# Layer-1 ranking and placement moved into the layer-0 edge sort, with the Vector engine's sort and message waits regrouped

A Trainium2 kernel in raw Bass, reviewed for correctness before it was run.

## The reference

~~~python
import numpy as np
import jax
import jax.numpy as jnp
def _softmax(x, axis=-1):
    return jax.nn.softmax(x, axis=axis)
def _gelu(x):
    return jax.nn.gelu(x, approximate=True)
def _silu(x):
    return jax.nn.silu(x)
def _sigmoid(x):
    return jax.nn.sigmoid(x)
def _layernorm(x, axis=-1, eps=1e-05):
    m = jnp.mean(x, axis=axis, keepdims=True)
    v = jnp.var(x, axis=axis, keepdims=True)
    return (x - m) / jnp.sqrt(v + eps)
def _scatter_add(tgt, idx, src, axis=0):
    return tgt.at[idx].add(src)
def _segment_sum(src, seg, n):
    return jax.ops.segment_sum(src, seg, n)
kernel_name = 'mk_gnn_preln_d2_gnn_r32_4285ae'
def setup_inputs(seed: int=0):
    np.random.seed(seed)
    _w = jnp.asarray
    def _rec_inputs():
        import jax
        import jax.numpy as jnp
        _gk = jax.random.key(seed)
        x = -0.0002117 + 1 * jax.random.normal(jax.random.fold_in(_gk, 1), (3125, 256), jnp.float32)
        src = jax.random.randint(jax.random.fold_in(_gk, 2), (50000,), 0, 3125, jnp.int32)
        dst = jnp.minimum((3125 * jax.random.uniform(jax.random.fold_in(_gk, 3), (50000,)) ** 2.0).astype(jnp.int32), 99999)
        _o = jnp.argsort(dst, stable=True)
        src = src[_o]
        dst = dst[_o]
        edge_type_8 = jax.random.randint(jax.random.fold_in(_gk, 13), (50000,), 0, 8, jnp.int32)
        edge_weight = jax.random.uniform(jax.random.fold_in(_gk, 14), (50000,), jnp.float32, 0.0, 1)
        return (x, src, dst, edge_type_8, edge_weight)
    x, src, dst, edge_type_8, edge_weight = _rec_inputs()
    def _L0_gnn_setup():
        import jax, jax.numpy as jnp
        import numpy as np
        N_NODES = 3125
        N_EDGES = 100000
        D_IN = 256
        D_OUT = 256
        key = jax.random.key(seed)
        k1, k2, k3, k4, k5, k6 = jax.random.split(key, 6)
        x = jax.random.normal(k1, (N_NODES, D_IN), dtype=jnp.float32)
        edge_src = jax.random.randint(k2, (N_EDGES,), 0, N_NODES, dtype=jnp.int32)
        edge_dst = jax.random.randint(k3, (N_EDGES,), 0, N_NODES, dtype=jnp.int32)
        edge_weight = jax.random.uniform(k4, (N_EDGES,), dtype=jnp.float32)
        weight = jax.random.normal(k5, (D_IN, D_OUT), dtype=jnp.float32) * 0.02
        bias = jax.random.uniform(k6, (D_OUT,), dtype=jnp.float32)
        return {'x': x, 'edge_src': edge_src, 'edge_dst': edge_dst, 'edge_weight': edge_weight, 'weight': weight, 'bias': bias}
    _L0_gnn_all = _L0_gnn_setup()
    _L0_gnn_in = {k: v for k, v in _L0_gnn_all.items() if k in ('weight', 'bias')}
    del _L0_gnn_all
    def _L1_gnn_setup():
        import jax, jax.numpy as jnp
        import numpy as np
        N_NODES = 50000
        N_EDGES = 25000
        D_IN = 256
        D_OUT = 256
        N_REL = 8
        key = jax.random.key(seed)
        k_x, k_ei, k_et, k_w = jax.random.split(key, 4)
        x = jax.random.normal(k_x, (N_NODES, D_IN), dtype=jnp.float32)
        edge_index = jax.random.randint(k_ei, (2, N_EDGES), 0, N_NODES, dtype=jnp.int32)
        edge_type = jax.random.randint(k_et, (N_EDGES,), 0, N_REL, dtype=jnp.int32)
        limit = float(np.sqrt(6.0 / (D_IN + D_OUT)))
        weight = jax.random.uniform(k_w, (N_REL, D_IN, D_OUT), dtype=jnp.float32, minval=-limit, maxval=limit)
        bias = jnp.zeros((D_OUT,), dtype=jnp.float32)
        return {'x': x, 'edge_index': edge_index, 'edge_type': edge_type, 'weight': weight, 'bias': bias}
    _L1_gnn_all = _L1_gnn_setup()
    _L1_gnn_in = {k: v for k, v in _L1_gnn_all.items() if k in ('weight', 'bias')}
    del _L1_gnn_all
    return {'x': x, 'src': src, 'dst': dst, 'edge_type_8': edge_type_8, 'edge_weight': edge_weight, 'L0_gnn_weight': _L0_gnn_in['weight'], 'L0_gnn_bias': _L0_gnn_in['bias'], 'L1_gnn_weight': _L1_gnn_in['weight'], 'L1_gnn_bias': _L1_gnn_in['bias']}
def reference(x, src, dst, edge_type_8, edge_weight, L0_gnn_weight, L0_gnn_bias, L1_gnn_weight, L1_gnn_bias):
    import jax
    import jax.numpy as jnp
    def _L0_gnn_ref(x, edge_src, edge_dst, edge_weight, weight, bias):
        import jax, jax.numpy as jnp
        import numpy as np
        N_NODES = 3125
        N_EDGES = 100000
        D_IN = 256
        D_OUT = 256
        support = x @ weight
        msgs = support[edge_src] * edge_weight[:, None]
        out = jax.ops.segment_sum(msgs, edge_dst, num_segments=N_NODES)
        return out + bias
    def _L1_gnn_ref(x, edge_index, edge_type, weight, bias):
        import jax, jax.numpy as jnp
        import numpy as np
        N_NODES = 50000
        N_EDGES = 25000
        D_IN = 256
        D_OUT = 256
        N_REL = 8
        num_nodes = x.shape[0]
        row, col = (edge_index[0], edge_index[1])
        xt = jnp.einsum('ni,rio->rno', x, weight)
        messages = xt[edge_type, col]
        out = jax.ops.segment_sum(messages, row, num_segments=num_nodes)
        return jax.nn.relu(out + bias)
    edge_index = jnp.stack([src, dst])
    h = jnp.maximum(_layernorm(x, axis=-1), 0.0)
    x = x + _L0_gnn_ref(h, src, dst, edge_weight, L0_gnn_weight, L0_gnn_bias)
    h = jnp.maximum(_layernorm(x, axis=-1), 0.0)
    x = x + _L1_gnn_ref(h, edge_index, edge_type_8, L1_gnn_weight, L1_gnn_bias)
    return x
_drawn_inputs = setup_inputs
def setup_inputs(seed=0):
    import zlib
    import numpy as np
    out = dict(_drawn_inputs(seed))
    spreads = {'L1_gnn_bias': (0.0, 0.466)}
    factors = {}
    for name, (base, spread) in spreads.items():
        noise = np.random.default_rng([zlib.crc32(name.encode()), seed]).standard_normal(out[name].shape)
        drawn = base * np.exp(spread * noise) if base else spread * noise
        out[name] = jnp.asarray(drawn.astype(out[name].dtype))
    for name, factor in factors.items():
        out[name] = (out[name] * factor).astype(out[name].dtype)
    return out
~~~

## The kernel before

This version passed the check below.

~~~python
import concourse.bass as bass
from concourse import mybir
from contextlib import ExitStack
def gnn_kernel(nc, x, src, dst, etype, ew, w0, b0, w1, b1, out):
    f32, i32 = mybir.dt.float32, mybir.dt.int32
    bf16, f16 = mybir.dt.bfloat16, mybir.dt.float16
    ALU = mybir.AluOpType
    ACT = mybir.ActivationFunctionType
    AX = mybir.AxisListType
    ds = bass.ds
    P = 128
    N, D = x.shape
    E = src.shape[0]
    R = w1.shape[0]
    KC = D // P
    NB = -(-N // P)
    NFULL = N // P
    NREST = N - NFULL * P
    NP = NB * P
    EP = 125
    EC = E // EP
    T = -(-E // P) + NB
    U = 16
    AHEAD = 8
    TI = T // U
    CI = EC // U
    assert EP * EC == E and TI * U == T and CI * U == EC and CI == NB and TI == CI + 1
    TU = 5
    assert NB % TU == 0 and D == KC * P and P == 128
    SR = 8
    G = 4
    EC0 = EC // 2
    U0 = EC0 // NB
    assert U0 * NB == EC0 and U0 == 2 * G
    LAG = 4
    FR = 2
    RF = 4
    NSF = (5, 2)
    EPS = 1e-5
    KEY_LOW = 16
    table0 = nc.dram_tensor("table0", [NP, D], f32, kind="Internal").ap()
    table1 = nc.dram_tensor("table1", [R * NP, D], f32, kind="Internal").ap()
    tables = (table0, table1)
    scattered = nc.dram_tensor("scattered", [P * T, 2], f32, kind="Internal").ap()
    ctx = ExitStack()
    with ctx:
        def sb(name, shape, dt=f32):
            return ctx.enter_context(nc.sbuf_tensor(name, shape, dt))
        def sem(name):
            return ctx.enter_context(nc.semaphore(name))
        iota_p = sb("iota_p", [P, P])
        iota_g16 = sb("iota_g16", [P, P, G], f16)
        iota_t16 = sb("iota_t16", [P, T], f16)
        part = sb("part", [P, 1])
        ident = sb("ident", [P, P])
        before = sb("before", [P, P])
        upto = sb("upto", [NB, NB])
        ones = sb("ones", [P, P])
        zeros16 = sb("zeros16", [P, T], bf16)
        bias0 = sb("bias0", [P, D])
        bias1 = sb("bias1", [P, D])
        w0_sb = sb("w0_sb", [P, KC, D])
        x_sb = sb("x_sb", [P, NB, D])
        x1_sb = sb("x1_sb", [P, NB, D])
        agg1 = x_sb
        st_sum = sb("st_sum", [P, NB])
        st_sq = sb("st_sq", [P, NB])
        st_mean = sb("st_mean", [P, NB])
        st_std = sb("st_std", [P, NB])
        rstd = sb("rstd", [P, NB])
        shift = sb("shift", [P, NB])
        bn6 = sb("bn6", [P, NB, 6])
        eps_t = sb("eps_t", [P, 1])
        h_ring = sb("h_ring", [P, TU, D])
        hT_ring = sb("hT_ring", [P, TU, KC, P])
        src_i = sb("src_i", [EP, EC], i32)
        dst_i = sb("dst_i", [EP, EC], i32)
        type_i = sb("type_i", [EP, EC], i32)
        ew_f = sb("ew_f", [EP, EC])
        ew16 = [sb(f"ew16_{i}", [EP, EC], bf16) for i in range(3)]
        tmp_i = sb("tmp_i", [EP, EC], i32)
        tmp_f = sb("tmp_f", [EP, EC])
        row_f = sb("row_f", [EP, EC])
        bucket = sb("bucket", [EP, EC], f16)
        key_lo = sb("key_lo", [EP, EC])
        hi16 = [sb(f"hi16_{i}", [EP, EC], f16) for i in range(2)]
        lo16 = [sb(f"lo16_{i}", [EP, EC], f16) for i in range(2)]
        pos_t = [sb(f"pos_t{i}", [EP, EC]) for i in range(2)]
        pos_p = [sb(f"pos_p{i}", [EP, EC], f16) for i in range(2)]
        mask_mem = sb("mask_mem", [P, NB * EC], bf16)
        mask = mask_mem[0:EP, :].rearrange("p (b c) -> p b c", b=NB)
        w1_sb = mask_mem[:, 0:2 * KC * R * D].bitcast(f32).rearrange("p (k r d) -> p k r d", k=KC, r=R)
        scan = sb("scan", [P, P * 80])
        scan3 = scan[0:EP, 0:NB * EC].rearrange("p (b c) -> p b c", b=NB)
        stage1 = scan[:, 0:TU * R * D].rearrange("p (u r d) -> p u r d", u=TU, r=R)
        row_tot = sb("row_tot", [EP, NB])
        tot_i = sb("tot_i", [P, NB], i32)
        tiles_f = sb("tiles_f", [P, NB])
        tile_end = sb("tile_end", [P, NB])
        offs = sb("offs", [P, NB])
        col_i = sb("col_i", [NB, 1], i32)
        col_f = sb("col_f", [NB, 1])
        col_end = sb("col_end", [NB, 1])
        ended = h_ring[0:NB, 1:TU, :].rearrange("p u d -> p (u d)")[:, 0:T]
        tile_off = [sb(f"tile_off{i}", [1, T], i32) for i in range(2)]
        oh_t = sb("oh_t", [EP, SR, T], bf16)
        oh_p = sb("oh_p", [EP, FR, P, G], f16)
        idx = [sb(f"idx{i}", [P, T], i32) for i in range(2)]
        local = [sb(f"local{i}", [P, T]) for i in range(2)]
        ew_s = sb("ew_s", [P, T])
        idx_ring = sb("idx_ring", [P, U], i32)
        rows = sb("rows", [P, U, D])
        oh_f = [sb(f"oh_f{k}", [EP, FR, P, G], f16)[:, :, :, :] for k in range(2)] + [
            rows[0:EP, 2 * k:2 * k + 2, :].bitcast(bf16).rearrange("p (r u) d -> p r (u d)", r=FR)
            .rearrange("p r (m g) -> p r m g", g=G) for k in range(3)]
        back = rows[:, 8:12, :].rearrange("p u d -> p (u d)")[:, 0:2 * T].rearrange("p (t k) -> p t k", k=2)
        spare = hT_ring[0:EP, 1:TU, :, :].rearrange("p u k m -> p (u k m)")
        pay = spare[:, 0:2 * EC0].rearrange("p (c k) -> p c k", k=2)
        place = spare[:, 2 * EC0:3 * EC0].bitcast(i32)
        pay_ring = sb("pay_ring", [EP, U0, 2])
        place_ring = sb("place_ring", [EP, U0], i32)
        oh_m = sb("oh_m", [P, U, P])
        free0 = oh_m[:, :, :].rearrange("p u m -> p (u m)")
        scratch = (free0, scan)
        bank = [ctx.enter_context(nc.psum_tensor(f"bank{i}", [P, 512], f32)) for i in range(8)]
        def transposed(u):
            return bank[(0, 1, 2, 5, 6)[u]][:, 0:D].rearrange("p (k n) -> p k n", k=KC)
        def table_bank(g):
            return bank[3 + g % 2]
        RANK = bank[7]
        def message_bank(u):
            return bank[2 + u // 2 % 4][:, u % 2 * D:(u % 2 + 1) * D]
        RING = 8
        G1 = R // 2
        assert G1 == 4
        s_const = sem("s_const")
        s_ident = sem("s_ident")
        s_edges = sem("s_edges")
        s_x = sem("s_x")
        s_w = sem("s_w")
        s_bias = sem("s_bias")
        s_dve = sem("s_dve")
        s_act = sem("s_act")
        s_mask = sem("s_mask")
        s_scan = sem("s_scan")
        s_rowtot = [sem(f"s_rowtot{i}") for i in range(2)]
        s_total = [sem(f"s_total{i}") for i in range(2)]
        s_colend = [sem(f"s_colend{i}") for i in range(2)]
        s_colcum = [sem(f"s_colcum{i}") for i in range(2)]
        s_ended = [sem(f"s_ended{i}") for i in range(2)]
        s_tilerow = [sem(f"s_tilerow{i}") for i in range(2)]
        s_ohp = sem("s_ohp")
        s_sortready = sem("s_sortready")
        s_sortfree = sem("s_sortfree")
        s_sorted = [sem(f"s_sorted{i}") for i in range(2)]
        s_decoded = [sem(f"s_decoded{i}") for i in range(2)]
        s_stats = [sem(f"s_stats{i}") for i in range(2)]
        s_std = [sem(f"s_std{i}") for i in range(2)]
        s_norm = [sem(f"s_norm{i}") for i in range(2)]
        s_h = [sem(f"s_h{i}") for i in range(2)]
        s_tp = [sem(f"s_tp{i}") for i in range(2)]
        s_hT = [sem(f"s_hT{i}") for i in range(2)]
        s_mm = [sem(f"s_mm{i}") for i in range(2)]
        s_staged = [sem(f"s_staged{i}") for i in range(2)]
        s_stored0 = sem("s_stored0")
        s_stored1 = [sem(f"s_stored1_{u}") for u in range(TU)]
        s_bankfree = [sem(f"s_bankfree{i}") for i in range(2)]
        s_agg = [sem(f"s_agg{i}") for i in range(2)]
        s_idx = sem("s_idx")
        s_gather = [sem(f"s_gather{u}") for u in range(U)]
        s_ohm = sem("s_ohm")
        s_ohw = sem("s_ohw")
        s_msg = sem("s_msg")
        s_acc = sem("s_acc")
        s_final = sem("s_final")
        s_out = sem("s_out")
        s_place = sem("s_place")
        s_zero = sem("s_zero")
        s_zeroed = sem("s_zeroed")
        s_pay = sem("s_pay")
        s_payring = sem("s_payring")
        s_scat = [sem(f"s_scat{u}") for u in range(U0)]
        s_back = sem("s_back")
        block = ctx.enter_context(nc.Block())
        @block.sync
        def _(sp):
            def edges(a):
                return a.rearrange("(p c) -> p c", p=EP)
            sp.dma_start(dst_i[:, :], edges(dst)).then_inc(s_edges, 16)
            sp.dma_start(src_i[:, :], edges(src)).then_inc(s_edges, 16)
            sp.dma_start(type_i[:, :], edges(etype)).then_inc(s_edges, 16)
            sp.dma_start(ew_f[:, :], edges(ew)).then_inc(s_edges, 16)
            sp.wait_ge(s_zero, 1)
            sp.dma_start(scattered.rearrange("(p a t) k -> p a (t k)", p=P, a=4),
                         zeros16[:, :].bitcast(f32).rearrange("p (a t) -> p a t", a=1)
                         .broadcast_to([P, 4, T // 2])).then_inc(s_zeroed, 16)
            sp.wait_ge(s_const, 2)
            sp.dma_start(x_sb[0:NREST, NFULL, :], x[NFULL * P:N, :]).then_inc(s_x, 16)
            sp.dma_start(x_sb[:, 0:NFULL, :],
                         x[0:NFULL * P, :].rearrange("(b p) d -> p b d", p=P)).then_inc(s_x, 16)
            sp.dma_start(w0_sb[:, :, :], w0.rearrange("(k p) d -> p k d", p=P)).then_inc(s_w, 16)
            sp.dma_start(bias0[:, :], b0.partition_broadcast(P)).then_inc(s_bias, 16)
            sp.dma_start(bias1[:, :], b1.partition_broadcast(P)).then_inc(s_bias, 16)
            with sp.Fori(0, NB) as b:
                sp.wait_ge(s_staged[0], b + 1)
                sp.dma_start(table0[ds(b * P, P), :], x1_sb[:, ds(b, 1), :]).then_inc(s_stored0, 16)
            for u in range(U0):
                sp.wait_ge(s_scat[u], 16 * NB)
            sp.dma_start(back, scattered.rearrange("(p t) k -> p t k", p=P)).then_inc(s_back, 16)
            sp.wait_ge(s_place, 1)
            for k in range(KC):
                sp.dma_start(w1_sb[:, k, :, :],
                             w1[:, k * P:(k + 1) * P, :].rearrange("r p d -> p r d")).then_inc(s_w, 16)
            table1_rows = table1.rearrange("(r n) d -> n r d", r=R)
            with sp.Fori(0, NB // TU) as i:
                for u in range(TU):
                    sp.wait_ge(s_bankfree[1], i * (TU * G1) + (u + 1) * G1)
                    sp.dma_start(table1_rows[ds(i * (TU * P) + u * P, P), :, :],
                                 stage1[:, u, :, :]).then_inc(s_stored1[u], 16)
            sp.wait_ge(s_final, 1)
            sp.dma_start(out[0:NFULL * P, :].rearrange("(b p) d -> p b d", p=P),
                         x1_sb[:, 0:NFULL, :]).then_inc(s_out, 16)
            sp.dma_start(out[NFULL * P:N, :], x1_sb[0:NREST, NFULL, :]).then_inc(s_out, 16)
            sp.wait_ge(s_out, 32)
        @block.gpsimd
        def _(pool):
            allow = dict(allow_small_or_imprecise_dtypes=True)
            nc.gpsimd.iota(iota_p[:, :], pattern=[[1, P]], base=0, channel_multiplier=0, **allow)
            nc.gpsimd.iota(iota_g16[:, :, :], pattern=[[1, P], [0, G]], base=0, channel_multiplier=0, **allow)
            nc.gpsimd.iota(iota_t16[:, :], pattern=[[1, T]], base=0, channel_multiplier=0, **allow)
            nc.gpsimd.iota(part[:, :], pattern=[[0, 1]], base=0, channel_multiplier=1, **allow)
            nc.gpsimd.memset(zeros16[:, :], 0.0).then_inc(s_zero, 1)
            nc.gpsimd.memset(eps_t[:, :], EPS)
            nc.gpsimd.memset(ones[:, :], 1.0).then_inc(s_const, 1)
            nc.gpsimd.memset(x_sb[:, NFULL, :], 0.0).then_inc(s_const, 1)
            def scatter_columns(i, first):
                for u in range(U0):
                    if u % G == 0:
                        if not first:
                            for v in range(u, u + G):
                                pool.wait_ge(s_scat[v], i * 16)
                        nc.gpsimd.tensor_copy(pay_ring[:, u:u + G, :], pay[:, ds(i * U0 + u, G), :])
                        nc.gpsimd.tensor_copy(place_ring[:, u:u + G],
                                              place[:, ds(i * U0 + u, G)]).then_inc(s_payring, 1)
                        pool.wait_ge(s_payring, i * (U0 // G) + (u // G + 1))
                        pool.nop(nofuse=True)
                    pool.indirect_dma_start(
                        out=scattered[:, :],
                        out_offset=bass.IndirectOffsetOnAxis(ap=place_ring[:, u:u + 1], axis=0),
                        in_=pay_ring[:, u, :], in_offset=None).then_inc(s_scat[u], 16)
            pool.wait_ge(s_zeroed, 16)
            pool.wait_ge(s_pay, 1)
            scatter_columns(0, True)
            with pool.Fori(1, NB) as i:
                scatter_columns(i, False)
            for layer in range(2):
                if layer == 0:
                    pool.wait_ge(s_stored0, 16 * NB)
                else:
                    for u in range(TU):
                        pool.wait_ge(s_stored1[u], 16 * (NB // TU))
                with pool.Fori(0, TI) as i:
                    for u in range(U):
                        if u % RF == 0:
                            pool.wait_ge(s_idx, i * (U // RF) + (u // RF + layer * (T // RF) + 1))
                            pool.nop(nofuse=True)
                        pool.indirect_dma_start(
                            out=rows[:, u, :], out_offset=None, in_=tables[layer][:, :],
                            in_offset=bass.IndirectOffsetOnAxis(ap=idx_ring[:, u:u + 1], axis=0),
                        ).then_inc(s_gather[u], 16)
        @block.scalar
        def _(act):
            steps = [0]
            def step(ins):
                steps[0] += 1
                ins.then_inc(s_act, 1)
                act.wait_ge(s_act, steps[0])
            act.wait_ge(s_x, 32)
            act.wait_ge(s_const, 2)
            with act.Fori(0, NB) as b:
                nc.scalar.activation(x1_sb[:, ds(b, 1), :], x_sb[:, ds(b, 1), :], ACT.Identity, scale=-1.0 / D,
                                     accum_out=st_mean[:, ds(b, 1)]).then_inc(s_stats[0], 1)
            act.wait_ge(s_stats[0], NB)
            with act.Fori(0, NB) as b:
                nc.scalar.activation(x1_sb[:, ds(b, 1), :], x_sb[:, ds(b, 1), :], ACT.Square,
                                     bias=st_mean[:, ds(b, 1)],
                                     accum_out=st_sq[:, ds(b, 1)]).then_inc(s_stats[0], 1)
            act.wait_ge(s_stats[0], 2 * NB)
            nc.scalar.activation(st_std[:, :], st_sq[:, :], ACT.Sqrt, bias=eps_t[:, 0:1],
                                 scale=1.0 / D).then_inc(s_std[0], 1)
            act.wait_ge(s_norm[0], 1)
            with act.Fori(0, NB) as b:
                nc.scalar.activation(h_ring[:, 0, :], x_sb[:, ds(b, 1), :], ACT.Relu, bias=shift[:, ds(b, 1)],
                                     scale=rstd[:, ds(b, 1)]).then_inc(s_h[0], 1)
                act.wait_ge(s_tp[0], b + 1)
                nc.scalar.activation(hT_ring[:, 0, :, :], transposed(3), ACT.Copy).then_inc(s_hT[0], 1)
                act.wait_ge(s_mm[0], b + 1)
                nc.scalar.activation(x1_sb[:, ds(b, 1), :], bank[6][:, 0:D], ACT.Copy).then_inc(s_staged[0], 1)
            def refill(layer, u, t):
                nc.scalar.activation(idx_ring[:, u:u + RF], idx[layer][:, ds(t, RF)], ACT.Copy).then_inc(s_idx, 1)
            def feed(layer, i, last):
                for u in range(U):
                    if layer == 0 and not (last and u + AHEAD >= U):
                        if u % AHEAD == 0:
                            act.wait_ge(s_ohm, i * (U // AHEAD) + (u // AHEAD + 2))
                        scaled((u + AHEAD) % U, i * U + (u + AHEAD))
                    if u % RF == RF - 1 and not last:
                        act.wait_ge(s_msg, i * U + (u + 1 + layer * T))
                        refill(layer, u + 1 - RF, i * U + (u + 1 - RF + U))
            def scaled(u, t):
                nc.scalar.activation(oh_m[:, u, :], oh_m[:, u, :], ACT.Copy,
                                     scale=ew_s[:, ds(t, 1)]).then_inc(s_ohw, 1)
            for layer in range(2):
                if layer == 1:
                    act.wait_ge(s_stats[1], 1)
                    nc.scalar.activation(st_std[:, :], st_sq[:, :], ACT.Sqrt, bias=eps_t[:, 0:1],
                                         scale=1.0 / D).then_inc(s_std[1], 1)
                    act.wait_ge(s_norm[1], 1)
                    for u in range(TU):
                        nc.scalar.activation(h_ring[:, u, :], x1_sb[:, u, :], ACT.Relu, bias=shift[:, u:u + 1],
                                             scale=rstd[:, u:u + 1]).then_inc(s_h[1], 1)
                    def hidden_group(i, last):
                        for u in range(TU):
                            act.wait_ge(s_tp[1], i * TU + (u + 1))
                            if not isinstance(i, int) or i > 0:
                                act.wait_ge(s_mm[1], i * (TU * G1) + (u + 1 - TU) * G1)
                            nc.scalar.activation(hT_ring[:, u, :, :], transposed(u),
                                                 ACT.Copy).then_inc(s_hT[1], 1)
                            if not last:
                                b = i * TU + (u + TU)
                                nc.scalar.activation(h_ring[:, u, :], x1_sb[:, ds(b, 1), :], ACT.Relu,
                                                     bias=shift[:, ds(b, 1)],
                                                     scale=rstd[:, ds(b, 1)]).then_inc(s_h[1], 1)
                    hidden_group(0, False)
                    with act.Fori(1, NB // TU - 1) as i:
                        hidden_group(i, False)
                    hidden_group(NB // TU - 1, True)
                act.wait_ge(s_decoded[layer], 1)
                if layer == 1:
                    act.wait_ge(s_msg, T)
                for u in range(0, U, RF):
                    refill(layer, u, u)
                if layer == 0:
                    act.wait_ge(s_ohm, 1)
                    for u in range(AHEAD):
                        scaled(u, u)
                with act.Fori(0, TI - 1) as i:
                    feed(layer, i, False)
                feed(layer, TI - 1, True)
        @block.vector
        def _(dve):
            steps = [0]
            def step(ins):
                steps[0] += 1
                ins.then_inc(s_dve, 1)
                dve.wait_ge(s_dve, steps[0])
            V = nc.vector
            dve.sem_inc(s_acc, 1)
            dve.wait_ge(s_const, 1)
            V.tensor_scalar(before[:, :], iota_p[:, :], part[:, 0:1], None, ALU.is_gt)
            V.tensor_scalar(upto[:, :], iota_p[0:NB, 0:NB], part[0:NB, 0:1], None, ALU.is_ge)
            step(V.tensor_scalar(ident[:, :], iota_p[:, :], part[:, 0:1], None, ALU.is_equal))
            V.sem_inc(s_ident, 1)
            def keys(layer):
                key_hi = pos_t[layer]
                node, other = (dst_i, src_i) if layer == 0 else (src_i, dst_i)
                step(V.tensor_scalar(tmp_i[:, :], node[:, :], 7, None, ALU.logical_shift_right))
                step(V.tensor_copy(bucket[:, :], tmp_i[:, :]))
                step(V.tensor_scalar(tmp_i[:, :], node[:, :], P - 1, None, ALU.bitwise_and))
                step(V.tensor_copy(key_lo[:, :], tmp_i[:, :]))
                if layer == 0:
                    step(V.tensor_copy(row_f[:, :], other[:, :]))
                else:
                    step(V.tensor_copy(row_f[:, :], type_i[:, :]))
                    step(V.tensor_copy(tmp_f[:, :], other[:, :]))
                    step(V.scalar_tensor_tensor(row_f[:, :], row_f[:, :], float(NP), tmp_f[:, :],
                                                ALU.mult, ALU.add))
                step(V.tensor_copy(tmp_i[:, :], row_f[:, :]))
                step(V.tensor_scalar(tmp_i[:, :], tmp_i[:, :], 4, None, ALU.logical_shift_right))
                step(V.tensor_copy(key_hi[:, :], tmp_i[:, :]))
                step(V.scalar_tensor_tensor(tmp_f[:, :], key_hi[:, :], -float(KEY_LOW), row_f[:, :],
                                            ALU.mult, ALU.add))
                step(V.tensor_scalar(hi16[layer][:, :], key_hi[:, :], 1.0, None, ALU.add))
                step(V.scalar_tensor_tensor(lo16[layer][:, :], tmp_f[:, :], float(P), key_lo[:, :],
                                            ALU.mult, ALU.add))
            def masks(b):
                return V.tensor_scalar(mask[:, ds(b, 1), :], bucket[:, :], b_col(b), None, ALU.is_equal)
            def totals(layer):
                step(V.tensor_copy(row_tot[:, :], scan3[:, :, EC - 1]))
                V.sem_inc(s_rowtot[layer], 1)
                dve.wait_ge(s_total[layer], 1)
                step(V.tensor_scalar(tiles_f[:, :], RANK[:, 0:NB], float(P - 1), None, ALU.add))
                step(V.tensor_copy(tot_i[:, :], tiles_f[:, :]))
                step(V.tensor_scalar(tot_i[:, :], tot_i[:, :], 7, None, ALU.logical_shift_right))
                step(V.tensor_copy(tiles_f[:, :], tot_i[:, :]))
                step(V.tensor_tensor_scan(tile_end[:, :], tiles_f[:, :], tiles_f[:, :], 0.0,
                                          ALU.add, ALU.max))
                step(V.tensor_tensor(tile_end[:, :], tile_end[:, :], tiles_f[:, :], ALU.subtract))
                step(V.tensor_scalar(tile_end[:, :], tile_end[:, :], float(P), -1.0, ALU.mult, ALU.add))
                step(V.tensor_tensor(offs[0:EP, :], tile_end[0:EP, :], RANK[0:EP, 32:32 + NB], ALU.add))
                step(V.tensor_scalar(col_f[:, :], RANK[0:NB, 64:65], float(P - 1), None, ALU.add))
                step(V.tensor_copy(col_i[:, :], col_f[:, :]))
                step(V.tensor_scalar(col_i[:, :], col_i[:, :], 7, None, ALU.logical_shift_right))
                V.tensor_copy(col_f[:, :], col_i[:, :]).then_inc(s_colend[layer], 1)
                dve.wait_ge(s_colcum[layer], 1)
                step(V.tensor_copy(col_end[:, :], RANK[0:NB, 65:66]))
                V.tensor_scalar(ended, iota_t16[0:NB, :], col_end[:, 0:1], None,
                                ALU.is_ge).then_inc(s_ended[layer], 1)
                dve.wait_ge(s_tilerow[layer], 1)
                step(V.tensor_scalar(tile_off[layer][:, :], RANK[0:1, 0:T], float(NB - 1), float(D),
                                     ALU.min, ALU.mult))
            def place_block(b):
                return V.scalar_tensor_tensor(scan3[:, ds(b, 1), :], scan3[:, ds(b, 1), :], offs[0:EP, ds(b, 1)],
                                              mask[:, ds(b, 1), :], ALU.add, ALU.mult)
            def positions(layer):
                step(V.tensor_reduce(tmp_f[:, :], scan3.rearrange("p b c -> p c b"), AX.X, ALU.add))
                step(V.tensor_copy(tmp_i[:, :], tmp_f[:, :]))
                step(V.tensor_scalar(tmp_i[:, :], tmp_i[:, :], 7, None, ALU.logical_shift_right))
                step(V.tensor_copy(pos_t[layer][:, :], tmp_i[:, :]))
                step(V.scalar_tensor_tensor(pos_p[layer][:, :], pos_t[layer][:, :], -float(P), tmp_f[:, :],
                                            ALU.mult, ALU.add))
            b_tab = iota_p
            def b_col(b):
                return b_tab[0:EP, ds(b, 1)]
            def scan_block(b):
                m = mask[:, ds(b, 1), :].rearrange("p a c -> p (a c)")
                s = scan3[:, ds(b, 1), :].rearrange("p a c -> p (a c)")
                return V.tensor_tensor_scan(s, m, m, 0.0, ALU.add, ALU.max)
            def sort_fields(layer, i, u):
                c = i * (U if layer else U0) + u
                r = u // G % FR
                dve.wait_ge(s_sortfree, c + (SR - G + layer * EC0))
                own = [EP, P, G]
                def cols(a):
                    return a[:, ds(c, G)].rearrange("p (m g) -> p m g", m=1).broadcast_to(own)
                V.tensor_tensor(oh_p[:, r, :, :], iota_g16[0:EP, :, :], cols(pos_p[layer]),
                                ALU.is_equal).then_inc(s_ohp, 1)
                dve.wait_ge(s_ohp, i * ((U if layer else U0) // G) + (u // G + 1 + layer * (EC0 // G)))
                for k, f in enumerate([hi16[layer], lo16[layer]] + (ew16 if layer == 0 else [])):
                    V.tensor_tensor(oh_f[k][:, r, :, :], oh_p[:, r, :, :], cols(f), ALU.mult)
            def sort_tile(layer, c, u, n1):
                dve.wait_ge(s_sortfree, n1)
                V.tensor_scalar(oh_t[:, u % SR, :], iota_t16[0:EP, :], pos_t[layer][:, ds(c, 1)], None,
                                ALU.is_equal).then_inc(s_sortready, 1)
            def decode(layer, bk):
                dve.wait_ge(s_sorted[layer], 1)
                dec_i, dec_j = (scratch[layer][:, k * T:(k + 1) * T].bitcast(i32) for k in (0, 1))
                dec_f, dec_g = (scratch[layer][:, k * T:(k + 1) * T] for k in (2, 3))
                step(V.tensor_copy(dec_g, bank[bk][:, 0:T]))
                step(V.scalar_tensor_tensor(dec_f, dec_g, float(KEY_LOW * P), bank[bk + 1][:, 0:T],
                                            ALU.mult, ALU.add))
                if layer == 0:
                    dve.wait_ge(s_back, 16)
                    step(V.tensor_tensor(dec_f, dec_f, back[:, :, 0], ALU.add))
                step(V.tensor_copy(dec_i, dec_f))
                step(V.tensor_scalar(dec_j, dec_i, 7, None, ALU.logical_shift_right))
                step(V.tensor_copy(dec_g, dec_j))
                step(V.tensor_scalar(idx[layer][:, :], dec_g, -float(KEY_LOW), 0.0, ALU.add, ALU.max))
                step(V.tensor_scalar(dec_j, dec_i, P - 1, None, ALU.bitwise_and))
                step(V.tensor_copy(local[layer][:, :], dec_j))
                step(V.tensor_scalar(dec_g, dec_f, 0.0, -2.0 * P, ALU.is_equal, ALU.mult))
                step(V.tensor_tensor(local[layer][:, :], local[layer][:, :], dec_g, ALU.add))
                if layer == 0:
                    step(V.tensor_copy(dec_g, bank[bk + 2][:, 0:T]))
                    step(V.tensor_tensor(dec_g, dec_g, bank[bk + 3][:, 0:T], ALU.add))
                    step(V.tensor_tensor(dec_g, dec_g, bank[bk + 4][:, 0:T], ALU.add))
                    step(V.tensor_tensor(ew_s[:, :], dec_g, back[:, :, 1], ALU.add))
                V.sem_inc(s_decoded[layer], 1)
            def one_hots(layer, t, u):
                own = [P, AHEAD, P]
                V.tensor_tensor(oh_m[:, u:u + AHEAD, :],
                                iota_p[:, :].rearrange("p (a m) -> p a m", a=1).broadcast_to(own),
                                local[layer][:, ds(t, AHEAD)].rearrange("p (a m) -> p a m", m=1).broadcast_to(own),
                                ALU.is_equal).then_inc(s_ohm, 1)
            dve.wait_ge(s_edges, 64)
            keys(0)
            step(V.tensor_copy(ew16[0][:, :], ew_f[:, :]))
            step(V.tensor_tensor(tmp_f[:, :], ew_f[:, :], ew16[0][:, :], ALU.subtract))
            step(V.tensor_copy(ew16[1][:, :], tmp_f[:, :]))
            step(V.tensor_tensor(ew16[2][:, :], tmp_f[:, :], ew16[1][:, :], ALU.subtract))
            with dve.Fori(0, NB) as b:
                masks(b).then_inc(s_mask, 1)
            dve.wait_ge(s_mask, NB)
            with dve.Fori(0, NB) as b:
                scan_block(b).then_inc(s_scan, 1)
            dve.wait_ge(s_scan, NB)
            totals(0)
            with dve.Fori(0, NB) as b:
                place_block(b).then_inc(s_scan, 1)
            dve.wait_ge(s_scan, 2 * NB)
            positions(0)
            own = slice(EC0, EC)
            step(V.scalar_tensor_tensor(pay[:, :, 0], hi16[0][:, own], float(KEY_LOW * P), lo16[0][:, own],
                                        ALU.mult, ALU.add))
            step(V.tensor_copy(pay[:, :, 1], ew_f[:, own]))
            step(V.scalar_tensor_tensor(place, pos_p[0][:, own], float(T), pos_t[0][:, own], ALU.mult, ALU.add))
            V.sem_inc(s_pay, 1)
            def sort_group(i):
                for u in range(U0):
                    if u % G == 0:
                        sort_fields(0, i, u)
                    sort_tile(0, i * U0 + u, u, i * U0 + (u + 1))
            def rank_group(i):
                masks(i).then_inc(s_mask, 1)
                dve.wait_ge(s_mask, i + (NB + 1))
                scan_block(i).then_inc(s_scan, 1)
            dve.wait_ge(s_std[0], 1)
            step(V.reciprocal(rstd[:, :], st_std[:, :]))
            step(V.tensor_tensor(shift[:, :], st_mean[:, :], rstd[:, :], ALU.mult))
            V.sem_inc(s_norm[0], 1)
            sort_group(0)
            keys(1)
            rank_group(0)
            with dve.Fori(1, NB) as i:
                sort_group(i)
                rank_group(i)
            dve.wait_ge(s_scan, 3 * NB)
            decode(0, 0)
            dve.wait_ge(s_x, 32)
            dve.wait_ge(s_bias, 32)
            dve.wait_ge(s_stored0, 16 * NB)
            V.tensor_tensor(x1_sb[:, :, :], x_sb[:, :, :],
                            bias0[:, :].rearrange("p (b d) -> p b d", b=1).broadcast_to([P, NB, D]), ALU.add)
            one_hots(0, 0, 0)
            totals(1)
            with dve.Fori(0, NB) as b:
                place_block(b).then_inc(s_scan, 1)
            dve.wait_ge(s_scan, 4 * NB)
            V.sem_inc(s_place, 1)
            positions(1)
            def accumulate(layer, t, u, n):
                acc = (x1_sb if layer == 0 else agg1)[:, :, :].rearrange("p b d -> p (b d)")
                off = dve.value_load(tile_off[layer][0:1, ds(t, 1)], min_val=0, max_val=(NB - 1) * D)
                if u % 2 == 0:
                    dve.wait_ge(s_msg, n + 2)
                dve.wait_ge(s_acc, n + 1)
                V.tensor_tensor(acc[:, ds(off, D)], acc[:, ds(off, D)], message_bank(u), ALU.add).then_inc(s_acc, 1)
            def message_group(layer, i, first, last, sort):
                for u in range(U):
                    if sort and u % G == 0:
                        sort_fields(1, i, u)
                    if sort:
                        sort_tile(1, i * U + u, u, i * U + (u + EC0 + 1))
                    if u % AHEAD == LAG and not (last and u + AHEAD > U):
                        one_hots(layer, i * U + (u + AHEAD - LAG), (u + AHEAD - LAG) % U)
                    if u >= LAG or not first:
                        accumulate(layer, i * U + (u - LAG), (u - LAG) % U, i * U + (u - LAG + layer * T))
                if last:
                    for u in range(U - LAG, U):
                        accumulate(layer, i * U + u, u, i * U + (u + layer * T))
            message_group(0, 0, True, False, True)
            with dve.Fori(1, CI) as i:
                message_group(0, i, False, False, True)
            decode(1, 0)
            message_group(0, TI - 1, False, True, False)
            dve.wait_ge(s_acc, T + 1)
            with dve.Fori(0, NB) as b:
                V.bn_stats(bn6[:, ds(b, 1), :], x1_sb[:, ds(b, 1), :]).then_inc(s_agg[0], 1)
            dve.wait_ge(s_agg[0], NB)
            step(V.tensor_tensor(st_mean[:, :], bn6[:, :, 1], bn6[:, :, 4], ALU.add))
            step(V.tensor_tensor(st_sum[:, :], bn6[:, :, 1], bn6[:, :, 4], ALU.subtract))
            step(V.tensor_tensor(st_sum[:, :], st_sum[:, :], st_sum[:, :], ALU.mult))
            step(V.tensor_tensor(st_sq[:, :], bn6[:, :, 2], bn6[:, :, 5], ALU.add))
            step(V.scalar_tensor_tensor(st_sq[:, :], st_sum[:, :], D / 4.0, st_sq[:, :], ALU.mult, ALU.add))
            V.sem_inc(s_stats[1], 1)
            dve.wait_ge(s_std[1], 1)
            step(V.reciprocal(rstd[:, :], st_std[:, :]))
            step(V.scalar_tensor_tensor(shift[:, :], st_mean[:, :], -0.5, rstd[:, :], ALU.mult, ALU.mult))
            V.sem_inc(s_norm[1], 1)
            def stage_group(i, first):
                for u in range(TU):
                    if not first:
                        dve.wait_ge(s_stored1[u], i * 16)
                    for g in range(G1):
                        dve.wait_ge(s_mm[1], i * (TU * G1) + (u * G1 + g + 1))
                        last = V.tensor_copy(stage1[:, u, 2 * g:2 * g + 2, :].rearrange("p r d -> p (r d)"),
                                             table_bank(g)[:, :])
                        last.then_inc(s_bankfree[1], 1)
            V.tensor_copy(agg1[:, :, :],
                          bias1[:, :].rearrange("p (b d) -> p b d", b=1).broadcast_to([P, NB, D]))
            stage_group(0, True)
            with dve.Fori(1, NB // TU) as i:
                stage_group(i, False)
            one_hots(1, 0, 0)
            message_group(1, 0, True, False, False)
            with dve.Fori(1, TI - 1) as i:
                message_group(1, i, False, False, False)
            message_group(1, TI - 1, False, True, False)
            dve.wait_ge(s_acc, 2 * T + 1)
            V.scalar_tensor_tensor(x1_sb[:, :, :], agg1[:, :, :], 0.0, x1_sb[:, :, :],
                                   ALU.max, ALU.add).then_inc(s_final, 1)
        @block.tensor
        def _(pe):
            TE = nc.tensor
            pe.sem_inc(s_sortfree, SR)
            def rank_products(layer):
                if layer == 0:
                    pe.wait_ge(s_const, 1)
                    pe.wait_ge(s_ident, 1)
                pe.wait_ge(s_rowtot[layer], 1)
                kw = dict(start=True, stop=True)
                TE.matmul(RANK[:, 0:NB], ones[0:EP, :], row_tot[:, :], **kw)
                TE.matmul(RANK[:, 32:32 + NB], before[0:EP, :], row_tot[:, :], **kw)
                TE.matmul(RANK[0:NB, 64:65], row_tot[:, :], ones[0:EP, 0:1], **kw).then_inc(s_total[layer], 1)
                pe.wait_ge(s_colend[layer], 1)
                TE.matmul(RANK[0:NB, 65:66], upto[:, :], col_f[:, :], **kw).then_inc(s_colcum[layer], 1)
                pe.wait_ge(s_ended[layer], 1)
                TE.matmul(RANK[0:1, 0:T], ones[0:NB, 0:1], ended, **kw).then_inc(s_tilerow[layer], 1)
            def transposes(i, u, first):
                pe.wait_ge(s_h[1], i * TU + (u + 1))
                if not first:
                    pe.wait_ge(s_hT[1], i * TU + (u + 1 - TU))
                for k in range(KC):
                    last = TE.transpose(transposed(u)[:, k, :], h_ring[:, u, k * P:(k + 1) * P], ident[:, :])
                last.then_inc(s_tp[1], 1)
            def table_rows(i, u, first):
                pe.wait_ge(s_hT[1], i * TU + (u + 1))
                for g in range(G1):
                    if not (first and u == 0 and g < 2):
                        pe.wait_ge(s_bankfree[1], i * (TU * G1) + (u * G1 + g + 1 - 2))
                    for k in range(KC):
                        last = TE.matmul(table_bank(g)[:, :], hT_ring[:, u, k, :],
                                         w1_sb[:, k, 2 * g:2 * g + 2, :].rearrange("p r d -> p (r d)"),
                                         start=(k == 0), stop=(k == KC - 1))
                    last.then_inc(s_mm[1], 1)
            def table():
                pe.wait_ge(s_w, 16 * (1 + KC))
                for u in range(TU):
                    transposes(0, u, True)
                for u in range(TU):
                    table_rows(0, u, True)
                    transposes(1, u, False)
                with pe.Fori(1, NB // TU - 1) as i:
                    for u in range(TU):
                        table_rows(i, u, False)
                        transposes(i + 1, u, False)
                for u in range(TU):
                    table_rows(NB // TU - 1, u, False)
            def sort_edges(layer, kind):
                for k in range(NSF[layer]):
                    last = TE.matmul(bank[k][:, 0:T], zeros16[0:EP, 0:P], zeros16[0:EP, :],
                                     start=(kind == "open"), stop=(kind == "close"))
                if kind == "close":
                    last.then_inc(s_sorted[layer], 1)
            def sort_tile(layer, u, n1):
                pe.wait_ge(s_sortready, n1)
                for k in range(NSF[layer]):
                    last = TE.matmul(bank[k][:, 0:T], oh_f[k][:, u // G % FR, :, u % G], oh_t[:, u % SR, :],
                                     start=False, stop=False)
                last.then_inc(s_sortfree, 1)
            def message(layer, i, u, first):
                n1 = i * U + (u + 1 + layer * T)
                if layer == 0:
                    pe.wait_ge(s_ohw, n1)
                else:
                    pe.wait_ge(s_ohm, i * (U // AHEAD) + (u // AHEAD + 1 + T // AHEAD))
                pe.wait_ge(s_gather[u], i * 16 + 16 * (1 + layer * TI))
                if u % 2 == 0 and not (first and u < RING and layer == 0):
                    pe.wait_ge(s_acc, i * U + (u + 3 - RING + layer * T))
                TE.matmul(message_bank(u), oh_m[:, u, :], rows[:, u, :],
                          start=True, stop=True).then_inc(s_msg, 1)
            rank_products(0)
            pe.wait_ge(s_w, 16)
            sort_edges(0, "open")
            with pe.Fori(0, NB) as i:
                for u in range(U0):
                    sort_tile(0, u, i * U0 + (u + 1))
                    if u == 1:
                        pe.wait_ge(s_h[0], i + 1)
                        for k in range(KC):
                            last = TE.transpose(transposed(3)[:, k, :], h_ring[:, 0, k * P:(k + 1) * P],
                                                ident[:, :])
                        last.then_inc(s_tp[0], 1)
                    if u == 5:
                        pe.wait_ge(s_hT[0], i + 1)
                        for k in range(KC):
                            last = TE.matmul(bank[6][:, 0:D], hT_ring[:, 0, k, :], w0_sb[:, k, :],
                                             start=(k == 0), stop=(k == KC - 1))
                        last.then_inc(s_mm[0], 1)
            sort_edges(0, "close")
            rank_products(1)
            pe.wait_ge(s_decoded[0], 1)
            sort_edges(1, "open")
            def group(layer, i, first, sort):
                for u in range(U):
                    message(layer, i, u, first)
                    if sort:
                        sort_tile(1, u, i * U + (EC0 + u + 1))
            group(0, 0, True, True)
            with pe.Fori(1, CI) as i:
                group(0, i, False, True)
            sort_edges(1, "close")
            group(0, TI - 1, False, False)
            table()
            group(1, 0, True, False)
            with pe.Fori(1, TI) as i:
                group(1, i, False, False)
_INS = ['x', 'src', 'dst', 'edge_type_8', 'edge_weight', 'L0_gnn_weight', 'L0_gnn_bias', 'L1_gnn_weight', 'L1_gnn_bias']
_OUTS = [((3125, 256), 'float32')]
def kernel(**inputs):
    import numpy as _np
    import concourse.bacc as _bacc
    from concourse import mybir as _mybir
    from concourse.bass_utils import run_bass_kernel_spmd as _run
    nc = _bacc.Bacc("TRN2", target_bir_lowering=False, num_devices=1)
    arrays, args = {}, []
    for name in _INS:
        a = _np.ascontiguousarray(inputs[name])
        arrays[f"in_{name}_dram"] = a
        args.append(nc.dram_tensor(f"in_{name}_dram", a.shape, _mybir.dt.from_np(a.dtype), kind="ExternalInput").ap())
    for i, (shape, dtype) in enumerate(_OUTS):
        dt = _mybir.dt.from_np(_np.dtype(dtype))
        args.append(nc.dram_tensor(f"out_{i}_dram", shape, dt, kind="ExternalOutput").ap())
    gnn_kernel(nc, *args)
    r = _run(nc, [arrays], core_ids=[0])
    return r.results[0]["out_0_dram"]
~~~

## The change

The layer-1 edge ranking (masks, scans, totals, placement) should finish while the layer-0 sort is still running, instead of after it. The first 13 sort trips now carry two rank blocks each, except trip 0, which carries one. `totals(1)` with `rank_products(1)` sits between the halves, and the last 12 trips carry two placement blocks each. The Vector engine also drops per-tile waits on `s_sortfree` that the per-group wait already implies, and waits on `s_msg` once per pair ahead of the sort tile, so that fewer waits stand directly in front of the accumulations.

~~~diff
--- before.py
+++ after.py
@@ -30,8 +30,9 @@
     SR = 8
     G = 4
     EC0 = EC // 2
     U0 = EC0 // NB
+    HALF = NB // 2 + 1
     assert U0 * NB == EC0 and U0 == 2 * G
     LAG = 4
     FR = 2
     RF = 4
@@ -437,10 +438,9 @@
                                 ALU.is_equal).then_inc(s_ohp, 1)
                 dve.wait_ge(s_ohp, i * ((U if layer else U0) // G) + (u // G + 1 + layer * (EC0 // G)))
                 for k, f in enumerate([hi16[layer], lo16[layer]] + (ew16 if layer == 0 else [])):
                     V.tensor_tensor(oh_f[k][:, r, :, :], oh_p[:, r, :, :], cols(f), ALU.mult)
-            def sort_tile(layer, c, u, n1):
-                dve.wait_ge(s_sortfree, n1)
+            def sort_tile(layer, c, u):
                 V.tensor_scalar(oh_t[:, u % SR, :], iota_t16[0:EP, :], pos_t[layer][:, ds(c, 1)], None,
                                 ALU.is_equal).then_inc(s_sortready, 1)
             def decode(layer, bk):
                 dve.wait_ge(s_sorted[layer], 1)
@@ -498,55 +498,59 @@
             def sort_group(i):
                 for u in range(U0):
                     if u % G == 0:
                         sort_fields(0, i, u)
-                    sort_tile(0, i * U0 + u, u, i * U0 + (u + 1))
-            def rank_group(i):
-                masks(i).then_inc(s_mask, 1)
-                dve.wait_ge(s_mask, i + (NB + 1))
-                scan_block(i).then_inc(s_scan, 1)
+                    sort_tile(0, i * U0 + u, u)
+            def rank_block(b):
+                masks(b).then_inc(s_mask, 1)
+                dve.wait_ge(s_mask, b + (NB + 1))
+                scan_block(b).then_inc(s_scan, 1)
             dve.wait_ge(s_std[0], 1)
             step(V.reciprocal(rstd[:, :], st_std[:, :]))
             step(V.tensor_tensor(shift[:, :], st_mean[:, :], rstd[:, :], ALU.mult))
             V.sem_inc(s_norm[0], 1)
             sort_group(0)
             keys(1)
-            rank_group(0)
-            with dve.Fori(1, NB) as i:
+            rank_block(0)
+            with dve.Fori(1, HALF) as i:
                 sort_group(i)
-                rank_group(i)
+                rank_block(i * 2 - 1)
+                rank_block(i * 2)
             dve.wait_ge(s_scan, 3 * NB)
-            decode(0, 0)
-            dve.wait_ge(s_x, 32)
+            totals(1)
+            with dve.Fori(HALF, NB) as i:
+                sort_group(i)
+                for k in range(2):
+                    place_block(i * 2 + (k - 2 * HALF)).then_inc(s_scan, 1)
+            place_block(NB - 1).then_inc(s_scan, 1)
+            dve.wait_ge(s_scan, 4 * NB)
+            V.sem_inc(s_place, 1)
+            positions(1)
             dve.wait_ge(s_bias, 32)
             dve.wait_ge(s_stored0, 16 * NB)
             V.tensor_tensor(x1_sb[:, :, :], x_sb[:, :, :],
                             bias0[:, :].rearrange("p (b d) -> p b d", b=1).broadcast_to([P, NB, D]), ALU.add)
+            decode(0, 0)
             one_hots(0, 0, 0)
-            totals(1)
-            with dve.Fori(0, NB) as b:
-                place_block(b).then_inc(s_scan, 1)
-            dve.wait_ge(s_scan, 4 * NB)
-            V.sem_inc(s_place, 1)
-            positions(1)
             def accumulate(layer, t, u, n):
                 acc = (x1_sb if layer == 0 else agg1)[:, :, :].rearrange("p b d -> p (b d)")
                 off = dve.value_load(tile_off[layer][0:1, ds(t, 1)], min_val=0, max_val=(NB - 1) * D)
-                if u % 2 == 0:
-                    dve.wait_ge(s_msg, n + 2)
                 dve.wait_ge(s_acc, n + 1)
                 V.tensor_tensor(acc[:, ds(off, D)], acc[:, ds(off, D)], message_bank(u), ALU.add).then_inc(s_acc, 1)
             def message_group(layer, i, first, last, sort):
                 for u in range(U):
                     if sort and u % G == 0:
                         sort_fields(1, i, u)
+                    if u % 2 == 0 and (u >= LAG or not first):
+                        dve.wait_ge(s_msg, i * U + (u - LAG + layer * T + 2))
                     if sort:
-                        sort_tile(1, i * U + u, u, i * U + (u + EC0 + 1))
+                        sort_tile(1, i * U + u, u)
                     if u % AHEAD == LAG and not (last and u + AHEAD > U):
                         one_hots(layer, i * U + (u + AHEAD - LAG), (u + AHEAD - LAG) % U)
                     if u >= LAG or not first:
                         accumulate(layer, i * U + (u - LAG), (u - LAG) % U, i * U + (u - LAG + layer * T))
                 if last:
+                    dve.wait_ge(s_msg, i * U + (U + layer * T))
                     for u in range(U - LAG, U):
                         accumulate(layer, i * U + u, u, i * U + (u + layer * T))
             message_group(0, 0, True, False, True)
             with dve.Fori(1, CI) as i:
@@ -661,9 +665,9 @@
                           start=True, stop=True).then_inc(s_msg, 1)
             rank_products(0)
             pe.wait_ge(s_w, 16)
             sort_edges(0, "open")
-            with pe.Fori(0, NB) as i:
+            def sort_group(i):
                 for u in range(U0):
                     sort_tile(0, u, i * U0 + (u + 1))
                     if u == 1:
                         pe.wait_ge(s_h[0], i + 1)
@@ -676,10 +680,14 @@
                         for k in range(KC):
                             last = TE.matmul(bank[6][:, 0:D], hT_ring[:, 0, k, :], w0_sb[:, k, :],
                                              start=(k == 0), stop=(k == KC - 1))
                         last.then_inc(s_mm[0], 1)
+            with pe.Fori(0, HALF) as i:
+                sort_group(i)
+            rank_products(1)
+            with pe.Fori(HALF, NB) as i:
+                sort_group(i)
             sort_edges(0, "close")
-            rank_products(1)
             pe.wait_ge(s_decoded[0], 1)
             sort_edges(1, "open")
             def group(layer, i, first, sort):
                 for u in range(U):
~~~

## The check

The check is the build for the chip, then a run in the instruction-level simulator with its race detector on. The run must end, and the outputs must be finite and agree with the reference within bounds. The ways it can end:

A. it passes
B. a data race: two accesses to the same memory (SBUF, PSUM or DRAM) that nothing orders, a PSUM bank conflict among them
C. a semaphore race: a wait that different increments can meet, or an increment or clear that is not ordered with a wait and can change what the wait sees
D. deadlock or hang: instructions wait on each other for ever, whether the build finds the cycle, the simulator stops, or the run times out
E. NaN or inf turns up in an output or on the way
F. wrong values: finite, but they differ from the reference by more than the check allows
G. a read of memory that was never written or still holds another tile's data, or an access out of bounds
H. the build refuses the kernel: no space, an operand or instruction that the hardware rules do not allow, or a check of the builder such as low-precision accumulation
I. the chip stops the program with an error

## The review, before the run

Sizes: NB=25, EC=400, EC0=200, U0=8, U=16, T=416, TI=26, HALF=13.

**`oh_t` reuse without its own wait (least trusted).** `sort_tile` lost `wait_ge(s_sortfree, n1)`. What remains is `dve.wait_ge(s_sortfree, c + (SR - G + layer * EC0))`, once per four columns.
- The semaphore starts at 8, so at column c the wait means c-4 tiles are consumed.
- Column c+3 overwrites the slot of column c-5, which needs exactly c-4 consumed. It is tight but sufficient.
- At the layer seam, c=0 waits for 204, so 196 tiles are consumed. Slots 0..3 last held columns 192..195. Safe.
- The `oh_f` and `oh_p` halves were already covered by this wait.

**Block counts.** `rank_block(0)` plus `i*2-1` and `i*2` for i=1..12 gives blocks 0..24.
- `s_mask` reaches 26+b for block b, as `b + (NB + 1)` asks.
- `s_scan` goes 50 to 75, which is `3 * NB`.
- Placement index `i * 2 + (k - 2 * HALF)` for i=13..24 gives 0..23. `place_block(NB - 1)` adds 24, so `s_scan` reaches 100.
- All `ds` ranges stay within 25.

**PE against Vector order.** PE runs groups 0..12, then `rank_products(1)`, then 13..24. Vector runs `sort_group(0)`, 1..12, `totals(1)`, then 13..24. The handshakes `s_rowtot`, `s_total`, `s_colend`, `s_colcum`, `s_ended` and `s_tilerow` interlock as in layer 0. ACT's layer-0 loop needs nothing directly from Vector after `s_norm[0]`.

**PSUM.** RANK is bank 7. The open sort groups hold banks 0..4; the transpose and x@w0 use 5 and 6. The Trainium skill's PSUM page says a starting matmul clears written-bits only in its own bank and quadrants, so the open sums survive. Vector's RANK reads are stepped before the next PE write there.

**Shared SBUF.**
- `ended` lies in `h_ring` slots 1..4; the layer-0 loop uses slot 0 only.
- `mask_mem` becomes `w1_sb` after `s_place`, which follows `wait_ge(s_scan, 4 * NB)`.
- `decode(0)` scratch is `oh_m`, first rewritten by `one_hots(0, 0, 0)` after the stepped decode.
- `decode(1)` scratch is `scan`, after `positions(1)`.
- `row_tot`, `offs` and `col_f` from layer 0 are finished with by `s_tilerow[0]` and `s_scan` 50.
- `keys(1)` writes only layer-1 arrays and temporaries.

**Removed `wait_ge(s_x, 32)`.** Vector reads `x_sb` after `s_std[0]` and `s_stored0`. Both come from ACT work that follows ACT's own `act.wait_ge(s_x, 32)`, so the load is ordered transitively. The x1 sum completes before the stepped `decode(0, 0)`, ahead of any accumulate.

**`s_w`.** PE's early wait for 16 cannot be met by the w1 loads. They need `s_place`, which needs PE to be past that wait.

**Moved `s_msg` wait.** At even u it asks for `i*U + u - LAG + 2`, the old value. The odd u that follows uses the same pair.
- Message u-3 needs PE past sort tile u-4, which Vector has already produced.
- At u=4 it needs messages through 16i+1. Their one-hots came at u=12 of the previous trip, and ACT scaled them at u=8 and 9 of that trip.
- At u=12 it needs messages through 16i+9. Their one-hots came at u=4, scaled at u=0 and 1 of the same ACT trip.
- PE's bank wait for message 16i+8 is 16i+2 accumulations; Vector has made 16i+8.
- The last-group wait for all 16 needs 16i+8 accumulations before message 14; 16i+12 exist.
- `one_hots` overwrites slots whose messages are now covered by an even later count.

**Waits before `decode(0)`.** `s_stored0` needs all 25 PE groups, whose tiles Vector has already issued. SP issues the `back` load before it waits on `s_place`. No cycle.

**Build.** The only new expression form is `i * 2 - 1`; negative constants were already added to loop values. Instructions, dtypes and arithmetic are unchanged, so numerics match.

A 88%, B 4%, C 2%, D 2%, E 0.5%, F 1%, G 0.5%, H 1.5%, I 0.5%.
Forecast: A.

## The result

The version passed the check.

## Why

The earlier version passed the same check, so what decides is whether the change keeps each order that the shared memory needs and closes no new cycle of waits. No run with a part left out is shown. The slips named below are not run.

**Sort tiles without their own wait.** The deleted wait asked for `i * U0 + (u + 1)`, which is c+1 to c+4 over the four columns of a group starting at column c. The wait kept in `sort_fields`, `dve.wait_ge(s_sortfree, c + (SR - G + layer * EC0))`, asks for c+4 in layer 0. In layer 1 the deleted values end at c+204, and the kept wait asks for c+204. The group wait therefore equals the largest deleted one. It runs before any tile of the group is written, so slot reuse in `oh_t` stays ordered. There is no slack: a constant one smaller would let column c+3 overwrite column c-5 while PE may still be reading it, a data race.

**The split at HALF.** HALF is 13. Vector runs sort groups 0 to 12 and then `totals(1)`. PE runs `with pe.Fori(0, HALF) as i:` and then `rank_products(1)`. Both stop after sort tile 103, so each signal in the handshake meets its wait. Had `rank_products(1)` stayed after the "close" matmuls, Vector would wait in `totals(1)` for `s_total[1]`. PE, with those products still ahead of it, would wait for sort tile 104, which Vector issues only after `totals(1)`: a deadlock.

**Block coverage.** `rank_block(0)`, then 2i-1 and 2i for i from 1 to 12, cover blocks 0 to 24 once each. `s_scan` goes from 50 to 75, as `dve.wait_ge(s_scan, 3 * NB)` asks. Placement covers 0 to 23 over trips 13 to 24, and `place_block(NB - 1)` brings the count to 100. With `HALF = NB // 2` only 23 blocks would be ranked before the wait for 75. The count would stop at 73 and Vector would hang there, if the kernel built: the placement index would also run to 25, past the last block.

**Rank products inside the open sort.** The sort sums stay open in banks 0 to 4, the dense path uses banks 5 and 6, and RANK is bank 7. The Trainium skill's PSUM page says a starting matmul clears written-bits only in its own bank and quadrants. Had RANK shared a bank with a sort sum, the partial sums would have been overwritten.

**Message waits.** At even u the new wait is `i * U + (u - LAG + layer * T + 2)`, the old value; the odd u that follows reads the other half of the same bank. The trailing four accumulations are covered by `dve.wait_ge(s_msg, i * U + (U + layer * T))`. Without the `+ 2` pairing, Vector could read one half of a bank while PE writes the other. Messages waited for at u need PE past sort tile u-4, which Vector has already issued.

**Reused memory.** `s_place` still follows `dve.wait_ge(s_scan, 4 * NB)`, so the w1 load cannot land on `mask_mem` while placement reads it. `decode(0, 0)` waits for `s_sorted[0]` and `s_back`. Neither these nor the Vector waits now ahead of it need `decode(0, 0)` to have run, so moving it later closes no cycle. The dropped `s_x` wait is replaced by the chain through ACT's own `act.wait_ge(s_x, 32)` and then `s_std[0]` and `s_stored0`.

The result does not show whether the new order is faster, nor how the check responds to any single slip.

## On a chip

The pass leaves open whether the regrouping saves time on a chip; no timing is shown. The moved work is ordered by semaphores in the code, and the Trainium skill's VectorE page warns that consecutive Vector instructions are not by themselves safe for read-after-write. The code answers that with its `step` waits and the counts on `s_scan` and `s_mask`, but nothing shown ran it on hardware.

## The review in hindsight

The forecast was right. The deciding step was to treat the deleted `s_sortfree` wait with numbers instead of trusting it: "Column c+3 overwrites the slot of column c-5, which needs exactly c-4 consumed. It is tight but sufficient." It then repeated the count at the layer seam, where the base changes to 204.

The same holds for the message wait. The review traced one-hots, ACT scaling, PE's bank wait and the accumulations at u=4 and u=12, where the wait now also stands ahead of `one_hots`. It also noted that SP loads `back` before waiting on `s_place`. The earlier order depended on that; in the new order Vector signals `s_place` before `decode(0, 0)`, so the two no longer hang on each other.

There was a shorter proof for the first point: the largest deleted value, `i * U0 + (u + 1)` in layer 0 and `i * U + (u + EC0 + 1)` in layer 1, at the last tile of a group, equals the remaining group wait. The review found the same fact by counting slots, so this is no flaw. For the new form `i * 2 - 1` the review pointed out that negative constants were already added to loop values; the build then accepted it.

## What to carry to other kernels

When a change deletes a wait, compare its largest value with the wait that remains and check that the remaining one runs before every access the old one guarded. When a handshake between engines is moved into a split loop, check that both engines split at the same trip, or count how far one may run ahead of the other. When a wait is moved earlier, trace whether everything it waits for can be produced from what the waiting engine has already issued. When a matmul group is left open across other starting matmuls, check that those write a different bank or different quadrants, because a starting matmul clears the written-bits of its whole bank in the quadrants it writes.
